# A change to a kernel

A Trainium2 kernel in raw Bass. Each change is traced through the code before it is run; then its result is given, and at the end why.

## The inputs

From the reference program:

~~~python
kernel_name = 'mk_seq_postln_d1_jaxref_r4_e7b352'
~~~

The reference program's inputs, by name, type and shape:

~~~text
L0_attn_x: float32 [1, 4096, 256]
L0_attn_time_decay: float32 [256]
L0_attn_time_first: float32 [256]
L0_attn_time_mix_k: float32 [1, 1, 256]
L0_attn_time_mix_v: float32 [1, 1, 256]
L0_attn_time_mix_r: float32 [1, 1, 256]
L0_attn_Wk: float32 [256, 256]
L0_attn_Wv: float32 [256, 256]
L0_attn_Wr: float32 [256, 256]
L0_attn_Wo: float32 [256, 256]
L0_ffn_w_gate: int32 [768, 256]
L0_ffn_w_up: int32 [768, 256]
L0_ffn_w_down: int32 [256, 768]
~~~

## The kernel

This version passes the check below. Parts that the changes do not touch are left out, as marked.

~~~python
import concourse.bass as bass
from concourse import mybir
from contextlib import ExitStack
def rwkv_swiglu_kernel(nc: bass.Bass, xT: bass.AP, x: bass.AP, params: bass.AP, wk: bass.AP, wv: bass.AP,
                       wr: bass.AP, wo: bass.AP, wg: bass.AP, wu: bass.AP, wd: bass.AP, out: bass.AP):
    f32 = mybir.dt.float32
    f32r = mybir.dt.float32r
    i32 = mybir.dt.int32
    ALU = mybir.AluOpType
    ACT = mybir.ActivationFunctionType
    P = 128
    T, C = x.shape
    H = wd.shape[0]
    N = 512
    NC = T // N + 1
    CH = C // P
    NT = N // P
    NM = H // P
    NP = NM - 2
    NH = 3
    SCALE = 1.0 / 127.0
    EPS = 1e-5
    EXACT = 4096.0
    START = -1e38
    DECAY, FIRST, MIX = 0, 1, 2
    K, V, R = range(3)
    IN_NEW, IN_OLD, OUT = range(3)
    NW = 3
    CAP = 30.0
# ... lines 30 to 33 left out
    with ctx:
        def sb(name, shape, dt=f32):
            return ctx.enter_context(nc.sbuf_tensor(name, shape, dt))
        def ps(name, shape):
            return ctx.enter_context(nc.psum_tensor(name, shape, f32))
        def sem(name):
            return ctx.enter_context(nc.semaphore(name))
        xt = sb("xt", [P, CH, N + 1])
# ... lines 42 to 47 left out
        wkT = sb("wkT", [P, CH, C])
        wrT = sb("wrT", [P, CH, C])
        wvT = sb("wvT", [P, CH, C])
# ... lines 51 to 62 left out
        out_of_range = sb("out_of_range", [P, 1])
        ones = sb("ones", [P, 1])
        zeros = sb("zeros", [P, C])
        wide = sb("wide", [1, 1], i32)
# ... lines 67 to 69 left out
        pmax = sb("pmax", [P, CH, N + 1])
        state = sb("state", [P, 2, CH, N + 1])
# ... lines 72 to 78 left out
        res1 = sb("res1", [P, NT, C])
        stats1 = sb("stats1", [P, NT, 6])
        mv1 = sb("mv1", [P, NT, 2])
        lnv1 = sb("lnv1", [P, NT])
        rstd1 = sb("rstd1", [P, NT])
        shift1 = sb("shift1", [P, NT])
        x1 = sb("x1", [P, NT, C])
# ... lines 86 to 103 left out
        bank_a = ps("bank_a", [P, 2, N])
        bank_b = ps("bank_b", [P, 2, N])
        bank_c = ps("bank_c", [P, 2, N])
        bank_d = ps("bank_d", [P, 2, N])
# ... lines 108 to 134 left out
        out_of_range_ready = sem("out_of_range_ready")
        out_of_range_total = sem("out_of_range_total")
        wide_ready = sem("wide_ready")
        num_ready_dve = sem("num_ready_dve")
        dx0_ready = sem("dx0_ready")
        kv0_mixed = sem("kv0_mixed")
        r0_scaled = sem("r0_scaled")
        r0_mixed = sem("r0_mixed")
        dx_ready = sem("dx_ready")
        dx_scaled = sem("dx_scaled")
        mixed = sem("mixed")
        k_ready = sem("k_ready")
        r_ready = sem("r_ready")
        v_ready = sem("v_ready")
        pmax_carried = sem("pmax_carried")
        pmax_ready = sem("pmax_ready")
        gap_ready = sem("gap_ready")
        args_ready = sem("args_ready")
        out_arg_ready = sem("out_arg_ready")
        wts_ready = sem("wts_ready")
        state_carried = sem("state_carried")
# ... lines 156 to 159 left out
        num_parts = sem("num_parts")
        ln_ready = sem("ln_ready")
        rec_ready = sem("rec_ready")
        recv_ready = sem("recv_ready")
        gated = sem("gated")
        rwkv_ready = sem("rwkv_ready")
# ... lines 166 to 170 left out
        rstd1_ready = sem("rstd1_ready")
        shift1_ready = sem("shift1_ready")
        x1_ready = sem("x1_ready")
        x1T_ready = sem("x1T_ready")
        x1hi_ready = sem("x1hi_ready")
# ... lines 176 to 193 left out
        def first(c):
            return isinstance(c, int) and c == 0
        def last(c):
            return isinstance(c, int) and c == NC - 1
        def steps(c):
            return N // 2 if isinstance(c, int) and c in (0, NC - 1) else N
        def start(c):
            return 0 if first(c) else c * N - N // 2
        def x1_of(c):
            return x1_last if last(c) else x1
        def gate_bank(c):
            return bank_c if last(c) else bank_a
        def up_bank(c):
            return bank_d if last(c) else bank_b
        def halved(c):
            return N // steps(c)
        def mixes(c):
            return (c - 2) * (3 * CH) + CH
        def place(c, i):
            return (1, 0, 2)[i] if isinstance(c, int) and c == 2 else i
        @block.sync
        def _(sp):
            def rows(c):
                return bass.ds(0 if first(c) else c * NT - NT // 2, steps(c) // P)
            def load_xt(c):
                if isinstance(c, int) and c == 2:
                    sp.wait_ge(v_ready, 2 * CH)
                if not (isinstance(c, int) and c == 1):
                    sp.wait_ge(mixed, mixes(c))
                sp.dma_start(xt[:, :, 0:steps(c) + 1],
                             xT_v[:, :, bass.ds(start(c), steps(c) + 1)]).then_inc(xt_in, 16)
            def load_xrow(c):
                if not first(c):
                    sp.wait_ge(res1_ready, c * 2)
                sp.dma_start(xrow[:, 0:steps(c) // P, :],
                             x_v[:, rows(c), :]).then_inc(xrow_in, 16)
            def store(c):
                sp.wait_ge(y_ready, c * NT + NT)
                sp.dma_start(out_v[:, rows(c), :], y[:, 0:steps(c) // P, :]).then_inc(stored, 16)
            def store_half(c, b):
                sp.wait_ge(y_ready, c * NT + 2 * b + 2)
                sp.dma_start(out_v[:, bass.ds(c * NT - NT // 2 + 2 * b, 2), :],
                             y[:, 2 * b:2 * b + 2, :]).then_inc(stored, 16)
# ... lines 237 to 271 left out
        def _(pool):
            def diff(c, h):
                if h == 0:
                    pool.wait_ge(xt_in, c * 16)
                n = steps(c)
                nc.gpsimd.tensor_tensor(dx[:, h, 0:n], xt[:, h, 1:n + 1], xt[:, h, 0:n],
                                        ALU.subtract).then_inc(dx_ready, 1)
            def mixing(c, s, i, h):
                pool.wait_ge(dx_scaled, (c - 1) * (3 * CH) + (place(c, i) * CH + h + 1))
                n = steps(c)
                nc.gpsimd.tensor_tensor(mix[:, s, i, h, 0:n], mix[:, s, i, h, 0:n], xt[:, h, 0:n],
                                        ALU.add).then_inc(mixed, 1)
            def den_sum(c, h):
                pool.wait_ge(bb_ready, c * CH + (h + 1))
                pool.wait_ge(rwkv_ready, c)
                n = steps(c)
                nc.gpsimd.tensor_tensor(den[:, h, 0:n], wts[:, OUT, h, 0:n], state[:, 1, h, 0:n],
                                        ALU.add).then_inc(den_ready, 1)
            def out_arg(c, h):
                pool.wait_ge(gap_ready, c * CH + (h + 1))
                n = steps(c)
                nc.gpsimd.tensor_scalar(wts[:, OUT, h, 0:n], gap[:, h, 0:n], par[:, FIRST, h:h + 1], CAP, ALU.add,
                                        ALU.min).then_inc(out_arg_ready, 1)
            def low_part(c, m):
                pool.wait_ge(hhi_ready, c * NM + (m + 1))
                if not first(c):
                    pool.wait_ge(ffn_ready, c * 2)
                n = steps(c)
                nc.gpsimd.tensor_tensor(hlo[:, m, 0:n], hid[:, m % NH, 0:n], hhi[:, m, 0:n].bitcast(f32),
                                        ALU.subtract).then_inc(hlo_ready, 1)
            def mix_chunk(c, s, which=range(3)):
                for i in which:
                    for h in range(CH):
                        mixing(c, s, i, h)
            def diffs(c):
                for h in range(CH):
                    diff(c, h)
            def round_(j, s, ffn, ahead):
                if not last(j):
                    den_sum(j, 0)
                    den_sum(j, 1)
                if ffn:
                    for m in range(NP):
                        low_part(j - 1, m)
                if j == 1:
                    mix_chunk(2, 0, [R])
                if ahead:
                    pool.wait_ge(rwkv_ready, j + 1)
                    diffs(j + 2)
                    if j > 1:
                        mix_chunk(j + 2, s)
                if not last(j):
                    out_arg(j + 1, 0)
                    out_arg(j + 1, 1)
                if j == 1:
                    mix_chunk(3, s)
            nc.gpsimd.memset(ident[:, :], 0.0).then_inc(ident_zero, 1)
            pool.wait_ge(ident_zero, 1)
            nc.gpsimd.affine_select(out=ident[:, :], in_=ident[:, :], compare_op=ALU.not_equal, fill=1.0, base=0,
                                    pattern=[[-1, P]], channel_multiplier=1).then_inc(ident_ready, 1)
            for h in range(CH):
                pool.wait_ge(r0_scaled, h + 1)
                nc.gpsimd.tensor_tensor(mix0[:, R, h, :], mix0[:, R, h, :], xt0[:, h, 0:steps(0)],
                                        ALU.add).then_inc(r0_mixed, 1)
            pool.wait_ge(par_in, 16)
            out_arg(0, 0)
            diffs(1)
            out_arg(0, 1)
            for w_out, w_int, w_in, w_ready in ((wg_r, wg_i, wg_in, wg_ready), (wu_r, wu_i, wu_in, wu_ready),
                                                (wd_r, wd_i, wd_in, wd_ready)):
                pool.wait_ge(w_in, 16)
                nc.gpsimd.tensor_copy(w_out[:, :, :], w_int[:, :, :]).then_inc(w_ready, 1)
            mix_chunk(1, 1, [R])
            out_arg(1, 0)
            out_arg(1, 1)
            diffs(2)
            mix_chunk(2, 0, [V, K])
            pool.wait_ge(wide_ready, 1)
            any_wide = pool.value_load(wide[0:1, 0:1], min_val=0, max_val=1)
            with pool.If(any_wide == 1):
                pool.wait_ge(squares_ready, 6)
                pool.wait_ge(wg_ready, 1)
                pool.wait_ge(wu_ready, 1)
                for w_int, w_f32 in ((wg_i, wg_f), (wu_i, wu_f), (wd_i, wd_f)):
                    nc.gpsimd.tensor_copy(w_f32, w_int[:, :, :]).then_inc(ffn_w_f32_ready, 1)
            round_(1, 1, True, True)
            round_(2, 0, True, True)
# ... lines 359 to 365 left out
        def _(sc):
            def weight(c, i, h):
# ... lines 368 to 372 left out
                nc.scalar.activation(wts[:, i, h, 0:n], wts[:, i, h, 0:n], ACT.Exp,
                                     scale=-1.0 if i == IN_OLD else 1.0).then_inc(wts_ready, 1)
            def scale_dx(c, s, i, h):
                sc.wait_ge(dx_ready, (c - 1) * CH + (h + 1))
                if not (isinstance(c, int) and c < 3):
                    sc.wait_ge([k_ready, v_ready, r_ready][i], (c - 1) * CH)
                n = steps(c)
                nc.scalar.activation(mix[:, s, i, h, 0:n], dx[:, h, 0:n], ACT.Copy,
                                     scale=par[:, MIX + i, h:h + 1]).then_inc(dx_scaled, 1)
            def scale_chunk(c, s, which=range(3)):
                for i in which:
                    for h in range(CH):
                        scale_dx(c, s, i, h)
            def norm1(c):
                if first(c) or last(c):
                    return
                sc.wait_ge(shift1_ready, c)
                sc.wait_ge(x1T_ready, c * CH)
                sc.wait_ge(res2_ready, c * 2)
                for q in range(steps(c) // P):
                    nc.scalar.activation(x1_of(c)[:, q, :], res1[:, q, :], ACT.Identity, bias=shift1[:, q:q + 1],
                                         scale=rstd1[:, q:q + 1]).then_inc(x1_ready, halved(c))
            def norm2(c, rows):
                if 0 in rows:
                    sc.wait_ge(shift2_ready, c + 1)
                    if not first(c):
                        sc.wait_ge(stored, c * 16)
                for q in rows:
                    nc.scalar.activation(y[:, q, :], res2[:, q, :], ACT.Identity, bias=shift2[:, q:q + 1],
                                         scale=rstd2[:, q:q + 1]).then_inc(y_ready, halved(c))
            def log_den(c):
                sc.wait_ge(den_ready, c * CH + CH)
                n = steps(c)
                nc.scalar.activation(den[:, :, 0:n], den[:, :, 0:n], ACT.Ln, scale=2.0).then_inc(ln_ready, 1)
            def reciprocal(c):
                sc.wait_ge(ln_ready, c + 1)
                n = steps(c)
                nc.scalar.activation(den[:, :, 0:n], den[:, :, 0:n], ACT.Exp, scale=-1.0).then_inc(rec_ready, 1)
            def receptance(c):
                sc.wait_ge(r_ready, c * CH + CH)
                if not first(c):
                    sc.wait_ge(gated, c)
                n = steps(c)
                nc.scalar.activation(recv[:, :, 0:n], bank_c[:, :, 0:n], ACT.Tanh, scale=0.5).then_inc(recv_ready, 1)
            def rstd(c, mv, lnv, rs, mv_ready, lnv_ready, rstd_ready):
                sc.wait_ge(mv_ready, c * NT + NT)
                nt = steps(c) // P
                nc.scalar.activation(lnv[:, 0:nt], mv[:, 0:nt, 1], ACT.Ln, bias=eps[:, 0:1]).then_inc(lnv_ready, 1)
                sc.wait_ge(lnv_ready, c + 1)
                nc.scalar.activation(rs[:, 0:nt], lnv[:, 0:nt], ACT.Exp, scale=-0.5).then_inc(rstd_ready, 1)
            def x1_high(c, h):
                sc.wait_ge(x1T_ready, c * CH + (h + 1))
                if not first(c):
                    sc.wait_ge(up_ready, c * NM)
                n = steps(c)
                nc.scalar.activation(x1hi[:, h, 0:n], bank_b[:, h, 0:n], ACT.Copy).then_inc(x1hi_ready, 1)
            def silu(c, m):
                sc.wait_ge(gate_ready, c * NM + (m + 1))
                if not (first(c) and m < 2):
                    sc.wait_ge(hid_ready, c * NM + (m - 1))
                n = steps(c)
                nc.scalar.activation(act[:, m % 2, 0:n], gate_bank(c)[:, m % 2, 0:n], ACT.Silu,
                                     scale=SCALE).then_inc(act_ready, 1)
            def hid_high(c, m):
                sc.wait_ge(hid_ready, c * NM + (m + 1))
                if not first(c):
                    sc.wait_ge(ffn_ready, c * 2)
                n = steps(c)
                nc.scalar.activation(hhi[:, m, 0:n], hid[:, m % NH, 0:n], ACT.Copy).then_inc(hhi_ready, 1)
            def round_(j, s, ahead, nxt):
                sc.preload_act_table_set("silu_and_others")
                row_at = {1: 0, 2: 1, 3: 2, 4: 3} if not (isinstance(j, int) and j < 2) else {}
                for m in range(NM):
                    silu(j - 1, m)
                    if m == 0 and not (isinstance(j, int) and j == 1):
                        receptance(j)
                    if m == 3:
                        hid_high(j - 1, m - 1)
                    if m in row_at and row_at[m] < steps(j - 2) // P:
                        norm2(j - 2, [row_at[m]])
                    if m not in (0, 3) and not (last(j) and m == NM - 1):
                        hid_high(j - 1, m - 1)
                if isinstance(j, int) and j == 1:
                    receptance(1)
                sc.preload_act_table_set("natural_log_exp_and_others")
                log_den(j)
                if not last(j):
                    hid_high(j - 1, NM - 1)
                reciprocal(j)
                if last(j):
                    hid_high(j - 1, NM - 2)
                    hid_high(j - 1, NM - 1)
                if isinstance(j, int) and j == 1:
                    scale_chunk(2, 0, [R])
                    first_norm(j, nxt)
                    scale_chunk(3, s)
                    return
                if ahead:
                    scale_chunk(j + 2, s)
                first_norm(j, nxt)
            def first_norm(j, nxt):
                rstd(j, mv1, lnv1, rstd1, mv1_ready, lnv1_ready, rstd1_ready)
                if first(j):
                    scale_chunk(1, 1, [R])
                    x1_high(0, 0)
                    x1_high(0, 1)
                    weights(1, 0)
                    weights(1, 1)
                    scale_chunk(2, 0, [V, K])
                    return
                norm1(j)
                if not first(j) and not last(j):
                    rstd(j - 1, mv2, lnv2, rstd2, mv2_ready, lnv2_ready, rstd2_ready)
                if nxt and not first(j):
                    weights(j + 1, 0, range(2))
                x1_high(j, 0)
                x1_high(j, 1)
                if nxt and not first(j):
                    weights(j + 1, 0, [OUT])
                if nxt:
                    weights(j + 1, 1)
            def range_check(n, i):
                w_int, w_in, half = ((wg_i, wg_in, 1), (wu_i, wu_in, 1), (wd_i, wd_in, NM // 2))[n]
                sc.wait_ge(w_in, 16)
                if n + i > 0:
                    sc.wait_ge(squares_ready, 2 * n + i)
                w_half = w_int[:, i * half:(i + 1) * half, :].rearrange("p a b -> p (a b)")
                nc.scalar.activation(y[:, :, :].rearrange("p a b -> p (a b)")[:, 0:H], w_half, ACT.Square,
                                     scale=1.0 / EXACT,
                                     accum_out=squares[:, 2 * n + i:2 * n + i + 1]).then_inc(squares_ready, 1)
            def weights(c, h, which=range(NW)):
                for i in which:
                    weight(c, i, h)
            nc.scalar.dma_start(par[:, :, :], params).then_inc(par_in, 16)
            nc.scalar.dma_start(wvT[:, :, :], wv.rearrange("(h p) d -> p h d", p=P)).then_inc(wv_in, 16)
            nc.scalar.dma_start(wrT[:, :, :], wr.rearrange("(h p) d -> p h d", p=P)).then_inc(wr_in, 16)
            sc.preload_act_table_set("exp_and_others")
            sc.wait_ge(par_in, 16)
            nc.scalar.activation(decay[:, :], par[:, DECAY, :], ACT.Exp).then_inc(decay_exp, 1)
            for h in range(CH):
                sc.wait_ge(dx0_ready, h + 1)
                nc.scalar.activation(mix0[:, R, h, :], dx0[:, h, :], ACT.Copy,
                                     scale=par[:, MIX + R, h:h + 1]).then_inc(r0_scaled, 1)
            weights(0, 0)
            scale_chunk(1, 1, [K])
            range_check(0, 0)
            weights(0, 1)
            receptance(0)
            sc.preload_act_table_set("natural_log_exp_and_others")
            range_check(0, 1)
            scale_chunk(1, 1, [V])
            range_check(1, 0)
            log_den(0)
            reciprocal(0)
            range_check(1, 1)
            range_check(2, 0)
            range_check(2, 1)
            first_norm(0, True)
            round_(1, 1, True, True)
            round_(2, 0, True, True)
            with sc.Fori(3, NC - 2, 2) as j:
                round_(j, 1, True, True)
                round_(j + 1, 0, True, True)
            round_(NC - 2, 1, False, True)
# ... lines 537 to 543 left out
            sc.preload_act_table_set("natural_log_exp_and_others")
            rstd(NC - 2, mv2, lnv2, rstd2, mv2_ready, lnv2_ready, rstd2_ready)
            norm2(NC - 2, range(NT))
            rstd(NC - 1, mv2, lnv2, rstd2, mv2_ready, lnv2_ready, rstd2_ready)
        @block.vector
        def _(dve):
            def carry_max(c):
                if first(c):
                    return
                n = steps(c - 1)
                nc.vector.tensor_copy(pmax[:, :, 0:1], pmax[:, :, n:n + 1]).then_inc(pmax_carried, 1)
            def running_max(c, h):
                dve.wait_ge(k_ready, c * CH + (h + 1))
                if not first(c):
                    dve.wait_ge(pmax_carried, c)
                n = steps(c)
                nc.vector.tensor_tensor_scan(pmax[:, h, 1:n + 1], neg_decay[:, h:h + 1].broadcast_to([P, n]),
                                             bank_a[:, h, 0:n], pmax[:, h, 0:1], ALU.add,
                                             ALU.max).then_inc(pmax_ready, 1)
            def gaps(c, h):
                dve.wait_ge(pmax_ready, c * CH + (h + 1))
                n = steps(c)
                nc.vector.tensor_tensor(gap[:, h, 0:n], bank_a[:, h, 0:n], pmax[:, h, 0:n],
                                        ALU.subtract).then_inc(gap_ready, 1)
            def exp_args(c, h):
                dve.wait_ge(gap_ready, c * CH + (h + 1))
                n = steps(c)
                for i in (IN_NEW, IN_OLD):
                    nc.vector.tensor_scalar(wts[:, i, h, 0:n], gap[:, h, 0:n], decay[:, h:h + 1], 0.0, ALU.add,
                                            ALU.max if i == IN_OLD else ALU.min).then_inc(args_ready, 1)
            def weights_there(c, h):
                dve.wait_ge(wts_ready, c * (NW * CH) + (NW * h + NW))
            def carry_state(c):
                if first(c):
                    return
                n = steps(c - 1)
                nc.vector.tensor_copy(state[:, :, :, 0:1], state[:, :, :, n:n + 1]).then_inc(state_carried, 1)
            def scan_bb(c, h):
                weights_there(c, h)
                if not first(c):
                    dve.wait_ge(state_carried, c)
                n = steps(c)
                nc.vector.tensor_tensor_scan(state[:, 1, h, 1:n + 1], wts[:, IN_OLD, h, 0:n], wts[:, IN_NEW, h, 0:n],
                                             state[:, 1, h, 0:1], ALU.mult, ALU.add).then_inc(bb_ready, 1)
            def new_kv(c, h):
                dve.wait_ge(v_ready, c * CH + (h + 1))
                n = steps(c)
                nc.vector.tensor_tensor(kv[:, h, 0:n], wts[:, IN_NEW, h, 0:n], bank_d[:, h, 0:n],
                                        ALU.mult).then_inc(kv_ready, 1)
            def scan_aa(c, h):
                dve.wait_ge(kv_ready, c * CH + (h + 1))
                n = steps(c)
                nc.vector.tensor_tensor_scan(state[:, 0, h, 1:n + 1], wts[:, IN_OLD, h, 0:n], kv[:, h, 0:n],
                                             state[:, 0, h, 0:1], ALU.mult, ALU.add).then_inc(aa_ready, 1)
            def den_sum(c):
                dve.wait_ge(bb_ready, c * CH + CH)
                if not first(c):
                    dve.wait_ge(rwkv_ready, c)
                n = steps(c)
                nc.vector.tensor_tensor(den[:, :, 0:n], wts[:, OUT, :, 0:n], state[:, 1, :, 0:n],
                                        ALU.add).then_inc(den_ready, CH)
            def num_new(c):
                dve.wait_ge(aa_ready, c * CH + CH)
                n = steps(c)
                nc.vector.tensor_tensor(kv[:, :, 0:n], wts[:, OUT, :, 0:n], bank_d[:, :, 0:n],
                                        ALU.mult).then_inc(num_parts, 1)
            def numerator(c):
                dve.wait_ge(num_parts, c + 1)
                dve.wait_ge(aa_ready, c * CH + CH)
                n = steps(c)
                nc.vector.tensor_tensor(num[:, :, 0:n], kv[:, :, 0:n], state[:, 0, :, 0:n],
                                        ALU.add).then_inc(num_ready_dve, 1)
            def gate_num(c):
                dve.wait_ge(num_ready_dve, c + 1)
                dve.wait_ge(recv_ready, c + 1)
                n = steps(c)
                nc.vector.scalar_tensor_tensor(out=num[:, :, 0:n], in0=recv[:, :, 0:n], scalar=1.0, in1=num[:, :, 0:n],
# ... lines 621 to 634 left out
            def mean_var(c, stats, mv, mv_ready):
                for q in range(steps(c) // P):
                    nc.vector.bn_aggr(mv[:, q, :], stats[:, q, :]).then_inc(mv_ready, halved(c))
# ... lines 638 to 646 left out
            def norm_rows(c, out, res, mv, rs, rstd_ready, ready, count):
                dve.wait_ge(rstd_ready, c + 1)
                for q in range(steps(c) // P):
                    nc.vector.tensor_scalar(out[:, q, :], res[:, q, :], mv[:, q, 0:1], rs[:, q:q + 1],
                                            ALU.subtract, ALU.mult).then_inc(ready, count)
            def shift_rows1(c):
                dve.wait_ge(rstd1_ready, c + 1)
                nt = steps(c) // P
                nc.vector.scalar_tensor_tensor(out=shift1[:, 0:nt], in0=mv1[:, 0:nt, 0], scalar=-1.0, in1=rstd1[:, 0:nt],
                                               op0=ALU.mult, op1=ALU.mult).then_inc(shift1_ready, 1)
            def x1_low(c, h):
                dve.wait_ge(x1hi_ready, c * CH + (h + 1))
                if not first(c):
                    dve.wait_ge(up_ready, c * NM)
                n = steps(c)
                nc.vector.tensor_tensor(x1lo[:, h, 0:n], bank_b[:, h, 0:n], x1hi[:, h, 0:n].bitcast(f32),
                                        ALU.subtract).then_inc(x1lo_ready, 1)
# ... lines 664 to 673 left out
            def low_part(c, m):
                dve.wait_ge(hhi_ready, c * NM + (m + 1))
                if not first(c):
                    dve.wait_ge(ffn_ready, c * 2)
                n = steps(c)
                nc.vector.tensor_tensor(hlo[:, m, 0:n], hid[:, m % NH, 0:n], hhi[:, m, 0:n].bitcast(f32),
                                        ALU.subtract).then_inc(hlo_last_ready, 1)
            def residual2(c, banks=range(2)):
                if not first(c) and not last(c):
                    dve.wait_ge(y_ready, c * NT)
                for b in banks:
                    dve.wait_ge(ffn_ready, c * 2 + halved(c) * (b + 1))
                    nc.vector.scalar_tensor_tensor(out=(res2_last if last(c) else res2)[:, 2 * b:2 * b + 2, :], in0=ffn[:, 2 * b:2 * b + 2, :],
                                                   scalar=SCALE * SCALE, in1=x1_of(c)[:, 2 * b:2 * b + 2, :],
                                                   op0=ALU.mult, op1=ALU.add).then_inc(res2_ready, halved(c))
# ... lines 689 to 693 left out
            def round_(j, ffn, nxt):
# ... lines 695 to 729 left out
                    residual2(j - 1, [0])
                    x1_low(j, 0)
                    x1_low(j, 1)
                    residual2(j - 1, [1])
                    return
                if first(j):
                    carry_max(1)
                    running_max(1, 0)
                    norm_stats1(0)
                    running_max(1, 1)
                    gaps(1, 0)
                    norm_rows(0, x1, res1, mv1, rstd1, rstd1_ready, x1_ready, halved(0))
                    gaps(1, 1)
                    range_flag()
                    exp_args(1, 0)
                    wide_flag()
                    exp_args(1, 1)
                    x1_low(0, 0)
                    x1_low(0, 1)
                    begin_recurrence(1)
                    return
                residual2(j - 1, range(2 // halved(j - 1)))
                row_stats(j - 1, res2, stats2, res2_ready, stats2_ready)
                dve.wait_ge(stats2_ready, (j - 1) * NT + NT)
                residual1_stats(j)
                dve.wait_ge(stats1_ready, j * NT + NT)
                carry_max(j + 1)
                mean_var(j, stats1, mv1, mv1_ready)
                mean_var(j - 1, stats2, mv2, mv2_ready)
                running_max(j + 1, 0)
                shift_rows1(j)
                running_max(j + 1, 1)
                gaps(j + 1, 0)
# ... lines 763 to 768 left out
            def range_flag():
                dve.wait_ge(squares_ready, 6)
                nc.vector.tensor_reduce(squares_max[:, :], squares[:, :], mybir.AxisListType.X,
                                        ALU.max).then_inc(squares_max_ready, 1)
                dve.wait_ge(squares_max_ready, 1)
                nc.vector.tensor_scalar(out_of_range[:, :], squares_max[:, :], 1.0, None,
                                        ALU.is_gt).then_inc(out_of_range_ready, 1)
            def wide_flag():
                dve.wait_ge(out_of_range_total, 1)
                nc.vector.tensor_scalar(wide[:, :], bank_c[0:1, 0, 0:1], 1.0, None, ALU.min).then_inc(wide_ready, 1)
            def begin_recurrence(c):
                carry_state(c)
                scan_bb(c, 0)
                new_kv(c, 0)
            def norm_stats1(c):
                residual1_stats(c)
                dve.wait_ge(stats1_ready, c * NT + NT)
                mean_var(c, stats1, mv1, mv1_ready)
# ... lines 787 to 789 left out
            nc.vector.memset(pmax[:, :, 0:1], START)
            nc.vector.memset(state[:, :, :, 0:1], 0.0).then_inc(consts_ready, 1)
            def mix0_step(i, h):
                dve.wait_ge(dx0_ready, h + 1)
# ... lines 794 to 805 left out
            dve.wait_ge(decay_exp, 1)
            nc.vector.tensor_scalar(neg_decay[:, :], decay[:, :], -1.0, None, ALU.mult).then_inc(decay_ready, 1)
            dve.wait_ge(consts_ready, 1)
            dve.wait_ge(decay_ready, 1)
            for h in range(CH):
                running_max(0, h)
                gaps(0, h)
                exp_args(0, h)
            round_(0, False, True)
            round_(1, True, True)
            round_(2, True, True)
            with dve.Fori(3, NC - 2) as j:
                round_(j, True, True)
            round_(NC - 2, True, True)
            round_(NC - 1, True, False)
            for m in range(NM):
                product(NC - 1, m)
                if m in (1, 2, 3, 4):
# ... lines 824 to 835 left out
        def _(pe):
            def keep_warm(bank, times):
                for _ in range(times):
                    nc.tensor.matmul(bank[:, 0, 0:C], zeros[:, 0:P], zeros[:, :], start=True, stop=True)
            def project(c, s, i, halves=range(CH)):
                w, bank, ready = ((wkT, bank_a, k_ready), (wvT, bank_d, v_ready), (wrT, bank_c, r_ready))[i]
                if first(c):
                    mixed0 = r0_mixed if i == R else kv0_mixed
                    before = 0 if i == R else i * CH
                    pe.wait_ge(mixed0, before + 1)
                elif isinstance(c, int) and c == 1:
                    pe.wait_ge(mixed, CH)
                else:
                    pe.wait_ge(mixed, mixes(c) + (place(c, i) + 1) * CH)
                n = steps(c)
                mixed_x = mix0 if first(c) else mix[:, s]
                if not first(c):
                    if i == K:
                        pe.wait_ge(gap_ready, c * CH)
                        if not (isinstance(c, int) and c < 2):
                            pe.wait_ge(res2_ready, (c - 1) * 2)
                    elif i == V:
                        pe.wait_ge(num_parts, c)
                for d in halves:
                    if i == R and not first(c):
                        pe.wait_ge(recv_ready, c)
                    for h in range(CH):
                        if first(c) and d == 0 and h > 0:
                            pe.wait_ge(mixed0, before + h + 1)
                        mm = nc.tensor.matmul(bank[:, d, 0:n], w[:, h, d * P:(d + 1) * P], mixed_x[:, i, h, 0:n],
                                              start=(h == 0), stop=(h == CH - 1))
                    mm.then_inc(ready, 1)
            def project_last_step(i, halves=range(CH)):
                w, bank = ((wkT, bank_a), (wvT, bank_d))[i]
                pe.wait_ge(xt_in, 16)
                if i == K:
                    pe.wait_ge(gap_ready, CH)
                else:
                    pe.wait_ge(num_parts, 1)
                for d in halves:
                    for h in range(CH):
                        nc.tensor.matmul(bank[:, d, :], w[:, h, d * P:(d + 1) * P], xt[:, h, 0:N],
                                         start=(h == 0), stop=False)
            def project_change(i):
                w, bank, ready = ((wkT, bank_a, k_ready), (wvT, bank_d, v_ready))[i]
                for d in range(CH):
                    for h in range(CH):
                        pe.wait_ge(dx_scaled, i * CH + h + 1)
                        mm = nc.tensor.matmul(bank[:, d, :], w[:, h, d * P:(d + 1) * P], mix[:, 1, i, h, :],
                                              start=False, stop=(h == CH - 1))
                    mm.then_inc(ready, 1)
            def attention_out(c):
                pe.wait_ge(rwkv_ready, c + 1)
                if not first(c):
                    pe.wait_ge(hid_ready, c * NM)
# ... lines 891 to 896 left out
            def transpose_x1(c):
                pe.wait_ge(x1_ready, c * NT + NT)
                for h in range(CH):
                    for q in range(steps(c) // P):
                        mm = nc.tensor.transpose(bank_b[:, h, q * P:(q + 1) * P], x1_of(c)[:, q, h * P:(h + 1) * P],
                                                 ident[:, :])
                    mm.then_inc(x1T_ready, 1)
# ... lines 904 to 925 left out
            def down(c, tiles, full):
                w = wd_f if full else wd_r
                if 0 in tiles:
                    if last(c):
                        pe.wait_ge(res2_ready, c * 2)
                    else:
                        pe.wait_ge(act_ready, c * NM + NM)
                for m in tiles:
                    pe.wait_ge(hhi_ready, c * NM + (m + 1))
                    if m < NP:
                        pe.wait_ge(hlo_ready, c * NP + (m + 1))
                    else:
                        pe.wait_ge(hlo_last_ready, c * (NM - NP) + (m - NP + 1))
                    for q in range(steps(c) // P):
                        for part in (hhi, hlo):
                            hp = part[:, m, q * P:(q + 1) * P]
                            mm = nc.tensor.matmul(ffn[:, q, :], hp.bitcast(f32) if full else hp, w[:, m, :],
                                                  start=(m == 0 and q % 2 == 0 and part is hhi),
                                                  stop=(m == NM - 1 and part is hlo), skip_group_check=True)
                        if m == NM - 1 and q % 2 == 1:
                            mm.then_inc(ffn_ready, halved(c))
            def ffn_products(j, full):
                if full:
                    pe.wait_ge(ffn_w_f32_ready, 3)
                gate_up(j - 1, range(2), full)
                gate_up(j - 1, range(2, NM), full)
                if last(j):
                    down(j - 1, range(NM // 2), full)
                    attention_out(j)
                    down(j - 1, range(NM // 2, NM), full)
                elif isinstance(j, int) and j == 1:
                    project(1, 1, R)
                    down(0, range(3), full)
                    project(2, 0, V)
                    down(0, range(3, NM), full)
                else:
                    down(j - 1, range(NM), full)
            def round_(j, s, ffn, nxt, full=False):
                if ffn:
                    ffn_products(j, full)
                if first(j):
                    project_last_step(K)
                    project_change(K)
                    project_last_step(V, [0])
                    pe.wait_ge(wo_in, 16)
                if not last(j):
                    attention_out(j)
                if first(j):
                    project_last_step(V, [1])
                    project_change(V)
                if nxt and not first(j):
                    project(j + 1, s, K)
                    if not (isinstance(j, int) and j == 1):
                        project(j + 1, s, V)
                if last(j + 1):
                    project(j + 1, s, R)
                if isinstance(j, int) and j == 1:
                    project(j + 1, s, R, [0])
                if first(j):
                    pe.wait_ge(ident_ready, 1)
                if last(j):
                    pe.wait_ge(recv_ready, NC)
                    keep_warm(bank_c, 2)
                transpose_x1(j)
                if first(j):
                    pe.wait_ge(recv_ready, 1)
                    pe.wait_ge(out_of_range_ready, 1)
                    nc.tensor.matmul(bank_c[0:1, 0, 0:1], ones[:, :], out_of_range[:, :],
                                     start=True, stop=True).then_inc(out_of_range_total, 1)
                    pe.wait_ge(wide_ready, 1)
                if nxt and not first(j) and not last(j + 1):
                    project(j + 1, s, R, [1] if isinstance(j, int) and j == 1 else range(CH))
            pe.wait_ge(zeros_ready, 1)
            keep_warm(bank_c, 4)
# ... lines 1000 to 1023 left out
def kernel(**inputs):
# ... lines 1025 to 1042 left out
    args = [nc.dram_tensor(k, v.shape, mybir.dt.from_np(v.dtype), kind="ExternalInput").ap()
            for k, v in arrays.items()]
    out = nc.dram_tensor("out", x.shape, mybir.dt.float32, kind="ExternalOutput").ap()
# ... lines 1046 to 1049 left out
~~~

## The check

Each version is built for the chip and then run in the instruction-level simulator with its race detector on. The run must end, and the outputs must be finite and agree with the reference within bounds. A version can fail by a data race, a semaphore race, a deadlock, NaN or inf, wrong values, a read of memory that it has not written, or a refusal by the build. The simulator fills memory that was never written with NaN and refuses most reads of bytes that still belong to an earlier tile.

## Change 1, to the kernel above

~~~diff
--- before.py
+++ after.py
@@ -140,6 +140,7 @@
         kv0_mixed = sem("kv0_mixed")
         r0_scaled = sem("r0_scaled")
         r0_mixed = sem("r0_mixed")
+        last_steps_done = sem("last_steps_done")
         dx_ready = sem("dx_ready")
         dx_scaled = sem("dx_scaled")
         mixed = sem("mixed")
@@ -207,8 +208,6 @@
             return bank_d if last(c) else bank_b
         def halved(c):
             return N // steps(c)
-        def mixes(c):
-            return (c - 2) * (3 * CH) + CH
         def place(c, i):
             return (1, 0, 2)[i] if isinstance(c, int) and c == 2 else i
         @block.sync
@@ -217,9 +216,9 @@
                 return bass.ds(0 if first(c) else c * NT - NT // 2, steps(c) // P)
             def load_xt(c):
                 if isinstance(c, int) and c == 2:
-                    sp.wait_ge(v_ready, 2 * CH)
-                if not (isinstance(c, int) and c == 1):
-                    sp.wait_ge(mixed, mixes(c))
+                    sp.wait_ge(last_steps_done, 1)
+                elif not (isinstance(c, int) and c == 1):
+                    sp.wait_ge(mixed, (c - 2) * (3 * CH))
                 sp.dma_start(xt[:, :, 0:steps(c) + 1],
                              xT_v[:, :, bass.ds(start(c), steps(c) + 1)]).then_inc(xt_in, 16)
             def load_xrow(c):
@@ -283,6 +282,7 @@
                                         ALU.add).then_inc(mixed, 1)
             def den_sum(c, h):
                 pool.wait_ge(bb_ready, c * CH + (h + 1))
+                pool.wait_ge(wts_ready, c * (NW * CH) + (NW * h + NW))
                 pool.wait_ge(rwkv_ready, c)
                 n = steps(c)
                 nc.gpsimd.tensor_tensor(den[:, h, 0:n], wts[:, OUT, h, 0:n], state[:, 1, h, 0:n],
@@ -292,6 +292,14 @@
                 n = steps(c)
                 nc.gpsimd.tensor_scalar(wts[:, OUT, h, 0:n], gap[:, h, 0:n], par[:, FIRST, h:h + 1], CAP, ALU.add,
                                         ALU.min).then_inc(out_arg_ready, 1)
+            def carry_max(c):
+                pool.wait_ge(gap_ready, (c - 1) * CH + CH)
+                n = steps(c - 1)
+                nc.gpsimd.tensor_copy(pmax[:, :, 0:1], pmax[:, :, n:n + 1]).then_inc(pmax_carried, 1)
+            def carry_state(c):
+                pool.wait_ge(num_ready_dve, c)
+                n = steps(c - 1)
+                nc.gpsimd.tensor_copy(state[:, :, :, 0:1], state[:, :, :, n:n + 1]).then_inc(state_carried, 1)
             def low_part(c, m):
                 pool.wait_ge(hhi_ready, c * NM + (m + 1))
                 if not first(c):
@@ -312,9 +320,13 @@
                     den_sum(j, 1)
                 if ffn:
                     for m in range(NP):
+                        if m == 2 and j == 1:
+                            mix_chunk(2, 0, [V])
                         low_part(j - 1, m)
                 if j == 1:
-                    mix_chunk(2, 0, [R])
+                    mix_chunk(2, 0, [K, R])
+                if not last(j):
+                    carry_state(j + 1)
                 if ahead:
                     pool.wait_ge(rwkv_ready, j + 1)
                     diffs(j + 2)
@@ -323,6 +335,8 @@
                 if not last(j):
                     out_arg(j + 1, 0)
                     out_arg(j + 1, 1)
+                    if not last(j + 1):
+                        carry_max(j + 2)
                 if j == 1:
                     mix_chunk(3, s)
             nc.gpsimd.memset(ident[:, :], 0.0).then_inc(ident_zero, 1)
@@ -337,15 +351,18 @@
             out_arg(0, 0)
             diffs(1)
             out_arg(0, 1)
+            carry_max(1)
+            pool.wait_ge(rwkv_ready, 1)
             for w_out, w_int, w_in, w_ready in ((wg_r, wg_i, wg_in, wg_ready), (wu_r, wu_i, wu_in, wu_ready),
                                                 (wd_r, wd_i, wd_in, wd_ready)):
                 pool.wait_ge(w_in, 16)
                 nc.gpsimd.tensor_copy(w_out[:, :, :], w_int[:, :, :]).then_inc(w_ready, 1)
-            mix_chunk(1, 1, [R])
             out_arg(1, 0)
             out_arg(1, 1)
+            carry_max(2)
+            carry_state(1)
+            pool.wait_ge(dx_scaled, 3 * CH)
             diffs(2)
-            mix_chunk(2, 0, [V, K])
             pool.wait_ge(wide_ready, 1)
             any_wide = pool.value_load(wide[0:1, 0:1], min_val=0, max_val=1)
             with pool.If(any_wide == 1):
@@ -384,9 +401,9 @@
                     for h in range(CH):
                         scale_dx(c, s, i, h)
             def norm1(c):
-                if first(c) or last(c):
+                if last(c):
                     return
-                sc.wait_ge(shift1_ready, c)
+                sc.wait_ge(shift1_ready, c + 1)
                 sc.wait_ge(x1T_ready, c * CH)
                 sc.wait_ge(res2_ready, c * 2)
                 for q in range(steps(c) // P):
@@ -444,16 +461,16 @@
                 row_at = {1: 0, 2: 1, 3: 2, 4: 3} if not (isinstance(j, int) and j < 2) else {}
                 for m in range(NM):
                     silu(j - 1, m)
-                    if m == 0 and not (isinstance(j, int) and j == 1):
+                    if m == 0:
                         receptance(j)
+                    if m in (1, 2) and isinstance(j, int) and j == 1:
+                        scale_dx(2, 0, V, m - 1)
                     if m == 3:
                         hid_high(j - 1, m - 1)
                     if m in row_at and row_at[m] < steps(j - 2) // P:
                         norm2(j - 2, [row_at[m]])
                     if m not in (0, 3) and not (last(j) and m == NM - 1):
                         hid_high(j - 1, m - 1)
-                if isinstance(j, int) and j == 1:
-                    receptance(1)
                 sc.preload_act_table_set("natural_log_exp_and_others")
                 log_den(j)
                 if not last(j):
@@ -463,7 +480,7 @@
                     hid_high(j - 1, NM - 2)
                     hid_high(j - 1, NM - 1)
                 if isinstance(j, int) and j == 1:
-                    scale_chunk(2, 0, [R])
+                    scale_chunk(2, 0, [K, R])
                     first_norm(j, nxt)
                     scale_chunk(3, s)
                     return
@@ -472,24 +489,15 @@
                 first_norm(j, nxt)
             def first_norm(j, nxt):
                 rstd(j, mv1, lnv1, rstd1, mv1_ready, lnv1_ready, rstd1_ready)
-                if first(j):
-                    scale_chunk(1, 1, [R])
-                    x1_high(0, 0)
-                    x1_high(0, 1)
-                    weights(1, 0)
-                    weights(1, 1)
-                    scale_chunk(2, 0, [V, K])
-                    return
                 norm1(j)
                 if not first(j) and not last(j):
                     rstd(j - 1, mv2, lnv2, rstd2, mv2_ready, lnv2_ready, rstd2_ready)
-                if nxt and not first(j):
+                if nxt:
                     weights(j + 1, 0, range(2))
                 x1_high(j, 0)
                 x1_high(j, 1)
-                if nxt and not first(j):
+                if nxt:
                     weights(j + 1, 0, [OUT])
-                if nxt:
                     weights(j + 1, 1)
             def range_check(n, i):
                 w_int, w_in, half = ((wg_i, wg_in, 1), (wu_i, wu_in, 1), (wd_i, wd_in, NM // 2))[n]
@@ -514,19 +522,21 @@
                 nc.scalar.activation(mix0[:, R, h, :], dx0[:, h, :], ACT.Copy,
                                      scale=par[:, MIX + R, h:h + 1]).then_inc(r0_scaled, 1)
             weights(0, 0)
+            weights(0, 1, range(2))
             scale_chunk(1, 1, [K])
-            range_check(0, 0)
-            weights(0, 1)
+            weights(0, 1, [OUT])
             receptance(0)
             sc.preload_act_table_set("natural_log_exp_and_others")
+            scale_chunk(1, 1, [V])
+            range_check(0, 0)
             range_check(0, 1)
-            scale_chunk(1, 1, [V])
-            range_check(1, 0)
             log_den(0)
             reciprocal(0)
+            range_check(1, 0)
             range_check(1, 1)
             range_check(2, 0)
             range_check(2, 1)
+            scale_chunk(1, 1, [R])
             first_norm(0, True)
             round_(1, 1, True, True)
             round_(2, 0, True, True)
@@ -547,11 +557,6 @@
             rstd(NC - 1, mv2, lnv2, rstd2, mv2_ready, lnv2_ready, rstd2_ready)
         @block.vector
         def _(dve):
-            def carry_max(c):
-                if first(c):
-                    return
-                n = steps(c - 1)
-                nc.vector.tensor_copy(pmax[:, :, 0:1], pmax[:, :, n:n + 1]).then_inc(pmax_carried, 1)
             def running_max(c, h):
                 dve.wait_ge(k_ready, c * CH + (h + 1))
                 if not first(c):
@@ -572,12 +577,7 @@
                     nc.vector.tensor_scalar(wts[:, i, h, 0:n], gap[:, h, 0:n], decay[:, h:h + 1], 0.0, ALU.add,
                                             ALU.max if i == IN_OLD else ALU.min).then_inc(args_ready, 1)
             def weights_there(c, h):
-                dve.wait_ge(wts_ready, c * (NW * CH) + (NW * h + NW))
-            def carry_state(c):
-                if first(c):
-                    return
-                n = steps(c - 1)
-                nc.vector.tensor_copy(state[:, :, :, 0:1], state[:, :, :, n:n + 1]).then_inc(state_carried, 1)
+                dve.wait_ge(wts_ready, c * (NW * CH) + (NW * h + 2))
             def scan_bb(c, h):
                 weights_there(c, h)
                 if not first(c):
@@ -597,6 +597,7 @@
                                              state[:, 0, h, 0:1], ALU.mult, ALU.add).then_inc(aa_ready, 1)
             def den_sum(c):
                 dve.wait_ge(bb_ready, c * CH + CH)
+                dve.wait_ge(wts_ready, c * (NW * CH) + NW * CH)
                 if not first(c):
                     dve.wait_ge(rwkv_ready, c)
                 n = steps(c)
@@ -604,6 +605,7 @@
                                         ALU.add).then_inc(den_ready, CH)
             def num_new(c):
                 dve.wait_ge(aa_ready, c * CH + CH)
+                dve.wait_ge(wts_ready, c * (NW * CH) + NW * CH)
                 n = steps(c)
                 nc.vector.tensor_tensor(kv[:, :, 0:n], wts[:, OUT, :, 0:n], bank_d[:, :, 0:n],
                                         ALU.mult).then_inc(num_parts, 1)
@@ -733,17 +735,16 @@
                     residual2(j - 1, [1])
                     return
                 if first(j):
-                    carry_max(1)
                     running_max(1, 0)
+                    running_max(1, 1)
                     norm_stats1(0)
-                    running_max(1, 1)
                     gaps(1, 0)
-                    norm_rows(0, x1, res1, mv1, rstd1, rstd1_ready, x1_ready, halved(0))
+                    shift_rows1(0)
                     gaps(1, 1)
+                    exp_args(1, 0)
                     range_flag()
-                    exp_args(1, 0)
+                    exp_args(1, 1)
                     wide_flag()
-                    exp_args(1, 1)
                     x1_low(0, 0)
                     x1_low(0, 1)
                     begin_recurrence(1)
@@ -753,7 +754,6 @@
                 dve.wait_ge(stats2_ready, (j - 1) * NT + NT)
                 residual1_stats(j)
                 dve.wait_ge(stats1_ready, j * NT + NT)
-                carry_max(j + 1)
                 mean_var(j, stats1, mv1, mv1_ready)
                 mean_var(j - 1, stats2, mv2, mv2_ready)
                 running_max(j + 1, 0)
@@ -775,9 +775,8 @@
                                         ALU.is_gt).then_inc(out_of_range_ready, 1)
             def wide_flag():
                 dve.wait_ge(out_of_range_total, 1)
-                nc.vector.tensor_scalar(wide[:, :], bank_c[0:1, 0, 0:1], 1.0, None, ALU.min).then_inc(wide_ready, 1)
+                nc.vector.tensor_scalar(wide[:, :], bank_b[0:1, 1, C:C + 1], 1.0, None, ALU.min).then_inc(wide_ready, 1)
             def begin_recurrence(c):
-                carry_state(c)
                 scan_bb(c, 0)
                 new_kv(c, 0)
             def norm_stats1(c):
@@ -814,7 +813,7 @@
             round_(0, False, True)
             round_(1, True, True)
             round_(2, True, True)
-            with dve.Fori(3, NC - 2) as j:
+            for j in range(3, NC - 2):
                 round_(j, True, True)
             round_(NC - 2, True, True)
             round_(NC - 1, True, False)
@@ -843,10 +842,8 @@
                     mixed0 = r0_mixed if i == R else kv0_mixed
                     before = 0 if i == R else i * CH
                     pe.wait_ge(mixed0, before + 1)
-                elif isinstance(c, int) and c == 1:
-                    pe.wait_ge(mixed, CH)
                 else:
-                    pe.wait_ge(mixed, mixes(c) + (place(c, i) + 1) * CH)
+                    pe.wait_ge(mixed, (c - 2) * (3 * CH) + (place(c, i) + 1) * CH)
                 n = steps(c)
                 mixed_x = mix0 if first(c) else mix[:, s]
                 if not first(c):
@@ -866,18 +863,22 @@
                                               start=(h == 0), stop=(h == CH - 1))
                     mm.then_inc(ready, 1)
             def project_last_step(i, halves=range(CH)):
-                w, bank = ((wkT, bank_a), (wvT, bank_d))[i]
+                w, bank = ((wkT, bank_a), (wvT, bank_d), (wrT, bank_c))[i]
                 pe.wait_ge(xt_in, 16)
                 if i == K:
                     pe.wait_ge(gap_ready, CH)
+                elif i == V:
+                    pe.wait_ge(num_parts, 1)
                 else:
-                    pe.wait_ge(num_parts, 1)
+                    pe.wait_ge(recv_ready, 1)
                 for d in halves:
                     for h in range(CH):
-                        nc.tensor.matmul(bank[:, d, :], w[:, h, d * P:(d + 1) * P], xt[:, h, 0:N],
-                                         start=(h == 0), stop=False)
+                        mm = nc.tensor.matmul(bank[:, d, :], w[:, h, d * P:(d + 1) * P], xt[:, h, 0:N],
+                                              start=(h == 0), stop=False)
+                if i == V and halves[-1] == CH - 1:
+                    mm.then_inc(last_steps_done, 1)
             def project_change(i):
-                w, bank, ready = ((wkT, bank_a, k_ready), (wvT, bank_d, v_ready))[i]
+                w, bank, ready = ((wkT, bank_a, k_ready), (wvT, bank_d, v_ready), (wrT, bank_c, r_ready))[i]
                 for d in range(CH):
                     for h in range(CH):
                         pe.wait_ge(dx_scaled, i * CH + h + 1)
@@ -954,7 +955,6 @@
                     attention_out(j)
                     down(j - 1, range(NM // 2, NM), full)
                 elif isinstance(j, int) and j == 1:
-                    project(1, 1, R)
                     down(0, range(3), full)
                     project(2, 0, V)
                     down(0, range(3, NM), full)
@@ -966,6 +966,7 @@
                 if first(j):
                     project_last_step(K)
                     project_change(K)
+                    project_last_step(R)
                     project_last_step(V, [0])
                     pe.wait_ge(wo_in, 16)
                 if not last(j):
@@ -988,9 +989,9 @@
                     keep_warm(bank_c, 2)
                 transpose_x1(j)
                 if first(j):
-                    pe.wait_ge(recv_ready, 1)
+                    project_change(R)
                     pe.wait_ge(out_of_range_ready, 1)
-                    nc.tensor.matmul(bank_c[0:1, 0, 0:1], ones[:, :], out_of_range[:, :],
+                    nc.tensor.matmul(bank_b[0:1, 1, C:C + 1], ones[:, :], out_of_range[:, :],
                                      start=True, stop=True).then_inc(out_of_range_total, 1)
                     pe.wait_ge(wide_ready, 1)
                 if nxt and not first(j) and not last(j + 1):
~~~

### Trace

**1. The diff, hunk by hunk.**
- New semaphore `last_steps_done`; `mixes` removed.
- `load_xt`: chunk 2 waits on `last_steps_done` only; later chunks on `mixed >= (c-2)*6`.
- Pool `den_sum` gains a `wts_ready` wait. `carry_max` (`pmax`) and `carry_state` (`state`) move from DVE to Pool.
- Pool `round_(1)` and prologue: `mix_chunk(1,1,[R])` is removed, chunk-2 mixes move into round 1, and waits on `rwkv_ready` and `dx_scaled` are added.
- ScalarE: `norm1(0)` now runs, `receptance(1)` moves earlier, `scale_dx(2,0,V,·)` goes inside the silu loop, and the `first_norm(0)` special case is removed. The prologue is reordered.
- DVE: `weights_there` threshold becomes `NW*h+2`, with new `wts_ready` waits. `shift_rows1(0)` replaces `norm_rows`. `wide_flag` reads `bank_b[0:1,1,C:C+1]`. `Fori` becomes `range`.
- PE: chunk-1 R is split into `project_last_step(R)` and `project_change(R)` in `bank_c`. The range matmul moves to `bank_b`.

CH = 2, since `den_sum(j,0)` and `den_sum(j,1)` cover h. So C = 256 and `steps(0)` = 256.

**2. Is `xt` of chunk 1 free when `load_xt(2)` overwrites it?**
The readers are PE `project_last_step` K, R, V and Pool `diffs(1)`. PE order is K, change K, R, V[0], `attention_out`, V[1], and the increment sits on the last V[1] matmul. The Trainium skill (TensorE: Matmul & The Clock Gate) states that matmuls complete in program order, so K and R are covered. `project_change(K)` waits for `dx_scaled` 1 and 2, which wait for `dx_ready` 1 and 2, so `diffs(1)` finished earlier. No Pool mix reads chunk-1 `xt` any more.

**3. Counts of `mixed` and `dx_scaled`.**
ScalarE order is K1 (1,2), V1 (3,4), R1 (5,6), V2 (7,8), K2 (9,10), R2 (11,12). `project_change(R)` waits for 5 and 6. `mixing(2,·,V)` waits for 6+0+h+1 = 7,8, K for 9,10 and R for 11,12, which matches `place`. `mixed` runs V 1,2, K 3,4, R 5,6. `project(2,V)` waits for 2, K for 4, R for 6, and `load_xt(3)` for 6. The counts agree. `diffs(2)` overwrites `dx` only after `dx_scaled >= 6`.

**4. Does `wts_ready` at `NW*h+2` mean the right weights?**
For c ≥ 1 the order is h0 NEW, OLD, OUT, then h1 NEW, OLD, OUT. The thresholds 2 and 5 cover both inputs. For c = 0 the fifth increment is h1 OLD and the sixth is h1 OUT. Every OUT reader now waits for 3 or 6 itself. The waits in `weight` are partly left out.

**5. `carry_max` on Pool: who still touches column 0 or column n of `pmax`?**
`carry_max(c)` waits for `gap_ready >= c*CH`. `gaps(c-1,h)` reads column 0 and had waited for `pmax_ready`, so both scans and both gaps are complete. `running_max(c,h)` waits for `pmax_carried >= c`. The calls are 1 and 2 in the prologue, then `j+2` per round up to NC-1, so the count equals c.

**6. `carry_state` on Pool.**
`carry_state(c)` waits for `num_ready_dve >= c`. That follows `numerator(c-1)`, which waited for `aa_ready` on both halves and reads `state[:,0,:,0:n]`.

The copy also writes `state[:,1,:,0:1]`, which `den_sum` reads. In Pool `round_(j)`, `den_sum(j,·)` precedes `carry_state(j+1)` on the same queue, with no `den_ready` wait. In round 1, `mix_chunk(2,0,[K,R])` waits for `dx_scaled` 9 to 12. ScalarE issues those after `log_den(1)`, which waited for `den_ready`, so the order is closed there. In rounds j ≥ 2 only the `low_part` calls lie between. They wait for `hhi_ready` of m < NP, produced before `log_den(j)`. The Trainium skill (GPSIMD Engine Reference) states that core k serves partitions 16k to 16k+15 and starts the next instruction when its share is finished, warning about reads across cores. Both instructions here use the same partitions, so that warning does not concern this write-after-read; its order stays open.

For `carry_state(1)`, the prologue's `pool.wait_ge(rwkv_ready, 1)` comes first. `divide` is left out, but `log_den(0)` waits for `den_ready` upstream of the reciprocal.

**7. Is there a wait cycle around chunk 1?**
Pool waits for `rwkv_ready >= 1`, which needs only chunk-0 work and `out_arg(0,·)`, both already issued. DVE then runs `running_max(1,·)`, which needs `carry_max(1)` and `project_change(K)`, both available. `norm_stats1(0)` needs `attention_out(0)`. V[0] needs `num_parts >= 1`, and R needs `recv_ready >= 1`.

ScalarE runs the range checks (DMA waits only), R1, `rstd(0)`, then `norm1(0)` waiting for `shift1_ready >= 1` from `shift_rows1(0)`. `weights(1,0,range(2))` needs `exp_args(1,0)`, which DVE issues next. `x1_high(0,·)` needs `transpose_x1(0)`, which needs `x1_ready` = 2 rows × `halved` 2 = 4. `weights(1,0,[OUT])` needs `out_arg(1,0)`, which Pool reaches after the weight copies. `begin_recurrence(1)` gets `state_carried` 1 from Pool.

In round 1, `scale_dx(2,V)` needs `diffs(2)` and `load_xt(2)`, released in step 2. Pool `den_sum(1,1)` needs `bb_ready` 4 from a DVE scan whose position is left out. `mix_chunk(2,0,[K,R])` needs `reciprocal(1)` to have issued, which needs only `den_sum(1,·)`. The printed lines show no cycle.

**8. `shift1_ready` and `x1`.**
One extra increment comes from `shift_rows1(0)`, and the wait rose to `c + 1`, so `norm1(1)` waits for 2. `shift1` of chunk 0 is rewritten after `rstd1_ready >= 2`. That increment comes from ScalarE after `norm1(0)`, and `x1_ready` was consumed through PE long before.

**9. `bank_c`: the open R group.**
`project_last_step(R)` starts the groups in `bank_c[:,0,:]` and `bank_c[:,1,:]` after `recv_ready >= 1`. `project_change(R)` adds with `start=False`. The range matmul has left `bank_c`, and no printed `start=True` clears those bits in between. The body of `attention_out` is left out. `receptance(1)` waits for `r_ready` 4.

**10. `bank_b`: the range matmul against `x1_high(0,1)`.**
`bank_b` is [128, 2, 512] fp32, so `bank_b[:,1,:]` is one 2 KiB bank. PE runs `transpose_x1(0)`, which writes `bank_b[:,1,0:256]` and increments `x1T_ready` to 2. Next come `project_change(R)`, `pe.wait_ge(out_of_range_ready, 1)` and `matmul(bank_b[0:1, 1, C:C + 1], ...)`, which is column 256, partition 0, in the same bank.

ScalarE `x1_high(0,1)` waits only for `x1T_ready >= 2` and reads `bank_b[:, 1, 0:256]` on all partitions. Is the matmul ordered against it? PE waits for `dx_scaled` 5,6 and `out_of_range_ready`. Both derive from ScalarE work issued before `x1_high`, and PE does not wait on `x1hi_ready`. ScalarE does not wait on `out_of_range_total`. The two are unordered.

DVE `wide_flag` reads column 256 of the same bank after `out_of_range_total`. The `x1hi_ready` waits on DVE come only later, in `x1_low`, so this read is also unordered against ScalarE.

The bytes are disjoint. The Trainium skill (PSUM — Partial Sum Buffer) states that two engines on one bank and quadrant collide even at disjoint columns, reads against reads included. Quadrant 0 is shared. In the old code the matmul went to `bank_c` behind `pe.wait_ge(recv_ready, 1)`, which kept ScalarE off that bank.

**11. Remaining places.**
The unrolled DVE loop makes `j` an int, which changes `first`, `last` and `steps` only at 0 and NC-1, outside the range. The Pool copies touch SBUF only, and no buffer grows.

**12. Weighing.**
Counts, carries and wait chains close as far as they are printed. The fault that rests wholly on printed lines is step 10: a PE write and a DVE read in bank `bank_b[:,1,:]`, quadrant 0, unordered against ScalarE `x1_high(0,1)`. All three follow closely on `transpose_x1(0)`. The missing order holds on every schedule and is met in round 0, before the weaker Pool write-after-read concern of step 6. The forecast is a PSUM bank conflict reported as a data race.

Verdict before the run: it fails with a data race (chance of passing: 33 in 100).

### Result

The version failed with a data race.

~~~text
PsumBankConflict: PSUM bank conflict (core 0): Activation READ(bank_b) and the earlier PE WRITE(bank_b) both use PSUM bank 3, partitions 0-31, and nothing orders them: the earlier instruction is PE instruction #49 and engine Activation is only synchronized with PE instructions through #44.
Prior Instruction I-2423 :  PE Matmult wait:S[out_of_range_ready]>=1 out=[dt.float32@bank_b_set+768:[[1024, 1], [1, 1]]] in=[dt.float32@out_of_range_set:[[1, 128], [1, 1]], dt.float32@ones_set:[[1, 128], [1, 1]]] start_tensor_calc=True stop_tensor_calc=True tile_size=(128, 32) tile_position=(0, 0)  update:S[out_of_range_total]++1
Current Instruction I-604 : ACT Activation wait:S[x1T_ready]>=2 out=[dt.float32r@x1hi_set+512:[[1024, 128], [1, 256]]] in=[dt.float32@bank_b_set+512:[[1024, 128], [1, 256]], 0, 1, 0] func=ActivationFunctionType.Copy  update:S[x1hi_ready]++1
~~~

## Trying a fix

Step 10 found it: PE instruction #49, the matmul into `bank_b[0:1, 1, C:C + 1]` (offset 768), shares bank 3, partitions 0-31, with ScalarE's `x1_high(0, 1)` at offset 512, which waits only for `x1T_ready` 2. A PE wait for `x1hi_ready` 2 orders both the matmul and the `wide_flag` read.

~~~diff
--- before.py
+++ after.py
@@ -992,4 +992,5 @@
                     project_change(R)
                     pe.wait_ge(out_of_range_ready, 1)
+                    pe.wait_ge(x1hi_ready, CH)
                     nc.tensor.matmul(bank_b[0:1, 1, C:C + 1], ones[:, :], out_of_range[:, :],
                                      start=True, stop=True).then_inc(out_of_range_total, 1)
~~~

PE now writes column 256 only after both `x1_high(0, h)` reads, and `wide_flag` follows through `out_of_range_total`. The new risk is a wait cycle: `x1_high(0, 1)` needs the earlier transposes, `norm1(0)` and `exp_args(1, 0)`, which DVE issues before `wide_flag`. None printed needs the range matmul. What stays open is a second fault in the moved Pool carries or in left-out lines, which weighs less than the closed order. Chance of passing: 80 in 100.

The patched version passed the check.

The pass confirms the missing order between the range matmul and `x1_high(0, 1)`, and the `wide_flag` read follows it; the patched version was not run on a chip. It cures the fault: `pe.wait_ge(x1hi_ready, CH)` counts 2, the smallest count that includes the `h = 1` read. It also gives up the overlap of the range matmul with `x1_high(0, 0)`, which reads another bank, and `wide_flag` now comes after both reads; `range_flag` does not wait for them. The matmul stays in `bank_b`.

## Why change 1 failed

The deciding rule comes from the Trainium skill (PSUM — Partial Sum Buffer): two engines on one bank and 32-partition quadrant must be ordered, even at disjoint columns.

In the original kernel the matmul wrote `bank_c` behind `pe.wait_ge(recv_ready, 1)`, after ScalarE had read that bank in `receptance(0)`. The change moved the output and kept no wait for the ScalarE reader of the new bank.

On a chip (not run), an overlap raises `PSUM_COLLISION` and can corrupt the read, according to the skill page.

The trace in hindsight. The forecast before the first run was right. Step 10 decided it and named the reported pair; its unordered `wide_flag` read is ordered in the patched version through `out_of_range_total`.

Step 7 is too narrow where it says that `rwkv_ready >= 1` "needs only chunk-0 work": `reciprocal(0)` stands on ScalarE behind `scale_chunk(1, 1, [K])` and `scale_chunk(1, 1, [V])`, which need `diffs(1)`, and behind two range checks, which need a weight load. Pool issues `diffs(1)` before that wait, so this closes no cycle. Its "DMA waits only" leaves out the `squares_ready` waits, which earlier range checks on the same engine satisfy. It is also too narrow in "which needs only `den_sum(1,·)`": `reciprocal(1)` also stands behind every `silu(0, m)` and all but the last `hid_high(0, m)` on ScalarE, and behind `hid_high(0, NM - 1)` too, which is issued between `log_den(1)` and `reciprocal(1)`. No cycle came of it, since the patched version keeps that order and passes.

Steps 4, 6, 7 and 9 leaned on left-out lines (`weight`, `divide`, DVE `round_`, `attention_out`). The patched version keeps those places, and the Pool write-after-read of step 6, unchanged, so the simulator accepts them. That settles nothing about the chip.

To carry over. When a small matmul output is moved into spare columns of a PSUM tensor, list every ScalarE and VectorE access to that bank and quadrant, not only to those bytes. For each access, find what orders it against the write and, where it is on another engine than the new reader, against that read too.
